# A change to a kernel

A Trainium2 kernel in Tile for eight cores. Each change is traced through the code before it is run; then its result is given, and at the end why.

## The kernel

This version passes the check below.

~~~python
import heapq
import numpy as np
import ml_dtypes
from concourse import mybir
BF = mybir.dt.bfloat16
F32 = mybir.dt.float32
U32 = mybir.dt.uint32
I32 = mybir.dt.int32
ACT = mybir.ActivationFunctionType
OP = mybir.AluOpType
EPS = 1e-5
G = 2
NB = 16
NBG = NB // G
TG = 512 // G
TI = TG // 128
NBLK = 2 * NBG
NEARLY = 3
PREP = 0.75
def input_shard_spec():
    return {"x": (("core_a", "core_b", "hbm"), None, None)}
def _consts():
    p = np.arange(128)
    ident = np.eye(128, dtype=np.float32)
    g16 = np.where((p[:, None] // 16) == np.arange(8)[None, :], 1.0 / 16, 0.0)
    gam = 1.0 - np.exp2(-5.0 - np.arange(8))
    t = np.arange(32)
    d = t[None, :] - t[:, None]
    decay = np.stack([np.where(d >= 0, np.exp(d * np.log(gm)), 0.0) * 0.25 for gm in gam], axis=1)
    decay = np.tile(decay.reshape(32, 256), (4, 1))
    dmask = np.zeros((128, NBLK), np.float32)
    rowoff = np.zeros((128, 1), np.float32)
    for i in range(NBLK):
        r = 32 * (i % 4) + i // 4
        dmask[r, i] = 1.0
        rowoff[r] = 128.0 * (i % 2)
    c1 = np.concatenate([ident, dmask, g16], axis=1).astype(ml_dtypes.bfloat16)
    bmask = ((p[:, None] // 32) % 2 == np.arange(2)[None, :]).astype(np.float32)
    iot = np.stack([2.0 * p, 2.0 * p + 1], axis=1)
    e8 = np.tile(np.arange(8)[None, :], (128, 1))
    cf = np.concatenate([iot, rowoff, np.full((128, 1), EPS), e8, np.full((128, 16), -0.5),
                         np.full((128, 4), 0.5), bmask], axis=1).astype(np.float32)
    return c1, cf, decay.astype(np.float32)
def kernel(tc, ins, outs):
    nc = tc.nc
    V, S, P, T, Y = nc.vector, nc.scalar, nc.gpsimd, nc.tensor, nc.sync
    x, out = ins["x"], outs[0]
    c1n, cfn, dcn = _consts()
    c1d = nc.inline_tensor(c1n, name="c1d")
    dcd = nc.inline_tensor(dcn, name="dcd")
    cfd = nc.inline_tensor(cfn, name="cfd")
    with tc.sbuf_pool(name="w", bufs=1) as wp, tc.sbuf_pool(name="s", bufs=1) as sp, \
            tc.psum_pool(name="pf", bufs=2) as pf, tc.psum_pool(name="pb", bufs=1) as pb, \
            tc.psum_pool(name="po", bufs=2) as po:
        def single(g, shape, dt, name):
            if g == 0:
                return po.tile(shape, dt, name=name, tag="op")
            return pf.tile(shape, dt, name=name, tag="f")
        def double(k, shape, dt, name):
            return pb.tile(shape, dt, name=name, tag=f"h{k % 2}")
        xs = wp.tile([128, NB, 2, 128], BF, name="xs")
        c1 = wp.tile([128, c1n.shape[1]], BF, name="c1")
        decay = wp.tile([128, 8, 32], F32, name="decay")
        cf = wp.tile([128, cfn.shape[1]], F32, name="cf")
        wz = wp.tile([128, 63], BF, name="wz")
        onesb = wp.tile([128, 128], BF, name="onesb")
        wkqg = wp.tile([128, 5, 128], BF, name="wkqg")
        wvi = wp.tile([128, 2, 128], BF, name="wvi")
        vz = [wp.tile([128, TI, 2, 4, 64], BF, name=f"vz{g}") for g in range(G)]
        onesrow = wp.tile([1, 512], BF, name="onesrow")
        o128 = wp.tile([1, 128], BF, name="o128")
        V.memset(wz[:], 0.0)
        V.memset(onesb[:], 1.0)
        V.memset(wkqg[:, 0:4, :], 0.0)
        for g in range(G):
            V.memset(vz[g][:], 0.0)
        V.memset(onesrow[:], 1.0)
        V.memset(o128[:], 1.0 / 128)
        vec = wp.tile([128, 4], BF, name="vec")
        col = lambda n: ins[n].rearrange("(d o) -> d o", o=1)
        S.dma_start(out=c1[:], in_=c1d[:, :])
        S.dma_start(out=wz[:, 31:32], in_=ins["L0_tok_W"].rearrange("o d -> d o"))
        S.dma_start(out=cf[:], in_=cfd[:, :])
        S.preload_act_table(ACT.Gelu_apprx_tanh)
        wqkvg = wp.tile([128, 4, 128], BF, name="wqkvg")
        w1 = wp.tile([128, 8, 512], BF, name="w1")
        for q in range(4):
            Y.dma_start(out=xs[:, 4 * q:4 * q + 4, :, :].rearrange("p b r d -> p b (r d)"),
                        in_=x[4 * q:4 * q + 4].rearrange("b (p r) d -> p b (r d)", r=2))
            if q == 1:
                for i, n in enumerate(["W_K", "W_Q", "W_V", "W_G"]):
                    Y.dma_start(out=wqkvg[:, i, :], in_=ins["L0_attn_" + n][:, :])
        for i, n in enumerate(["L0_ffn_ln_g", "L0_ffn_ln_b", "L0_attn_gn_weight"]):
            P.dma_start(out=vec[:, i:i + 1], in_=col(n))
        b1 = wp.tile([1, 4096], BF, name="b1")
        P.dma_start(out=b1[:], in_=ins["L0_ffn_b1"].rearrange("(o e) h -> o (e h)", o=1))
        P.dma_start(out=decay[:].rearrange("p h t -> p (h t)"), in_=dcd[:, :])
        gnb = wp.tile([1, 128], BF, name="gnb")
        P.dma_start(out=gnb[:], in_=ins["L0_attn_gn_bias"].rearrange("(o d) -> o d", o=1))
        wg = wp.tile([128, 8], BF, name="wg")
        P.dma_start(out=wg[:], in_=ins["L0_ffn_Wg"][:, :])
        b2 = wp.tile([8, 128], BF, name="b2")
        P.dma_start(out=b2[:], in_=ins["L0_ffn_b2"][:, :])
        for q in range(2):
            Y.dma_start(out=w1[:, 4 * q:4 * q + 4, :], in_=ins["L0_ffn_W1"][4 * q:4 * q + 4].rearrange("e d h -> d e h"))
        wo0 = wp.tile([128, 128], BF, name="wo0")
        Y.dma_start(out=wo0[:], in_=ins["L0_attn_W_O"][:, :])
        ogb = wp.tile([128, 2, 128], BF, name="ogb")
        Y.dma_start(out=ogb[:, 0, :], in_=ins["L0_ffn_out_g"].rearrange("(o d) -> o d", o=1).broadcast_to([128, 128]))
        Y.dma_start(out=ogb[:, 1, :], in_=ins["L0_ffn_out_b"].rearrange("(o d) -> o d", o=1).broadcast_to([128, 128]))
        w2 = wp.tile([128, 8, 4, 128], BF, name="w2")
        for q in range(2):
            Y.dma_start(out=w2[:, 4 * q:4 * q + 4].rearrange("p e c d -> p e (c d)"),
                        in_=ins["L0_ffn_W2"][4 * q:4 * q + 4].rearrange("e (p c) d -> p e (c d)", c=4))
        identb, dmask, g16 = c1[:, 0:128], c1[:, 128:128 + NBLK], c1[:, 128 + NBLK:136 + NBLK]
        iot, rowoff, epsc, e8, mh, ph, bmask = (cf[:, 0:2], cf[:, 2:3], cf[:, 3:4], cf[:, 4:12], cf[:, 12:28], cf[:, 28:32],
                                                cf[:, 32:34])
        identf = wp.tile([128, 128], F32, name="identf")
        jcb = wp.tile([128, 128], BF, name="jcb")
        vecf = wp.tile([128, 4], F32, name="vecf")
        mm = wp.tile([128, 128], BF, name="mm")
        lnb128 = wp.tile([128, 1], F32, name="lnb128")
        wgf = wp.tile([128, 8], F32, name="wgf")
        wo = wp.tile([128, 128], BF, name="wo")
        w1p = wp.tile([128, 8, 512], BF, name="w1p")
        lng, lnb, gnw = (vecf[:, i:i + 1] for i in range(3))
        st = [dict() for _ in range(G)]
        def prep_a():
            V.tensor_scalar(out=jcb[:], in0=identb, scalar1=-1.0 / 128, scalar2=None, op0=OP.add)
            P.tensor_copy(out=wvi[:, 1, :], in_=identb)
            P.tensor_copy(out=identf[:], in_=identb)
            P.tensor_copy(out=vecf[:, 0:3], in_=vec[:, 0:3])
            P.tensor_scalar(out=lnb128[:], in0=lnb, scalar1=1.0 / 128, scalar2=None, op0=OP.mult)
            P.tensor_scalar(out=mm[:], in0=jcb[:], scalar1=lng, scalar2=lnb128[:], op0=OP.mult, op1=OP.add)
            P.tensor_copy(out=wgf[:], in_=wg[:])
            P.tensor_scalar(out=wo[:], in0=wo0[:], scalar1=0.5, scalar2=None, op0=OP.mult)
        def centre():
            ps = pf.tile([128, 4, 128], F32, name="wps", tag="f")
            T.matmul(ps[:].rearrange("p a b -> p (a b)"), lhsT=jcb[:], rhs=wqkvg[:].rearrange("p a b -> p (a b)"), start=True, stop=True)
            yield 0.7
            vs = wp.tile([128, 8], F32, name="vs")
            vc = wp.tile([128, 128], F32, name="vc")
            S.copy(out=vc[:], in_=ps[:, 2, :])
            yield 0.3
            V.tensor_reduce(out=vs[:], in_=vc[:].rearrange("p (h k) -> p h k", k=16), axis=mybir.AxisListType.X, op=OP.add)
            yield 0.3
            pr = lambda a: a.rearrange("p (h e k) -> p h e k", e=2, k=16)
            for e in range(2):
                S.copy(out=pr(wkqg[:, e, :])[:, :, e, :], in_=pr(ps[:, 0, :])[:, :, e, :])
            pr2 = lambda a: a.rearrange("p (g r k) -> p g r k", r=2, k=32)
            for r in range(2):
                S.copy(out=pr2(wkqg[:, 2 + r, :])[:, :, r, :], in_=pr2(ps[:, 1, :])[:, :, r, :])
            V.scalar_tensor_tensor(out=wvi[:, 0, :].rearrange("p (h k) -> p h k", k=16),
                                   in0=vs[:].unsqueeze(2).broadcast_to([128, 8, 16]), scalar=-1.0 / 16,
                                   in1=vc[:].rearrange("p (h k) -> p h k", k=16), op0=OP.mult, op1=OP.add)
            yield 0.6
            S.copy(out=wkqg[:, 4, :], in_=ps[:, 3, :])
        def prep_w1(k, es):
            ps = double(k, [128, 2, 512], F32, "w1ps")
            for e in es:
                T.matmul(ps[:, e % 2], lhsT=mm[:], rhs=w1[:, e, :], start=True, stop=False)
                T.matmul(ps[:, e % 2], lhsT=o128[:], rhs=b1[:, 512 * e:512 * e + 512], start=False, stop=True)
                S.copy(out=w1p[:, e, :], in_=ps[:, e % 2])
                yield PREP
        def front(g):
            t, b0, s = str(g), g * NBG, st[g]
            sb = lambda shape, dt, name: sp.tile(shape, dt, name=name + t)
            xT = sb([128, NBG, 2, 128], BF, "xT")
            sc = single(g, [128, 128], F32, "sc")
            tp = []
            for q in range(2):
                tp.append(double(q, [128, 2, 1024], BF, "tp"))
                for bl in range(4):
                    for r in range(2):
                        c = (bl % 2 * 2 + r) * 128
                        T.transpose(tp[q][:, bl // 2, c:c + 128], xs[:, b0 + 4 * q + bl, r, :], identb)
                if q == 0:
                    yield 1.0
                dst = xT[:, 4 * q:4 * q + 4].rearrange("p b r t -> p (b r t)")
                if g == 0:
                    V.tensor_copy(out=dst[:, 0:512], in_=tp[q][:, 0, 0:512])
                else:
                    S.copy(out=dst[:, 0:512], in_=tp[q][:, 0, 0:512])
                S.copy(out=dst[:, 512:1024], in_=tp[q][:, 1, 0:512])
            yield 1.0
            for i in range(NBLK):
                bl, half = i // 2, i % 2
                j, k = i % 4, i // 4
                T.matmul(sc[32 * j:32 * j + 32, :].rearrange("p (t r) -> p r t", r=2), lhsT=wz[:, 31 - k:63 - k],
                         rhs=xT[:, bl, :, 64 * half:64 * half + 64],
                         start=(k == 0), stop=(k == NBLK // 4 - 1), tile_position=(0, 32 * j))
                if i == 7:
                    yield 0.8
            yield 0.5
            m = sb([128, 2, 8], F32, "m")
            idx = sb([128, 2, 8], U32, "idx")
            mr = sb([128, 128], F32, "mr")
            V.max(out=m[:, 0, :], in_=sc[:])
            yield 0.33
            V.match_replace(out=mr[:], in_to_replace=m[:, 0, :], in_values=sc[:], imm_value=-3.0e38)
            yield 0.2
            V.max_index(out=idx[:, 0, :], in_max=m[:, 0, :], in_values=sc[:])
            V.max(out=m[:, 1, :], in_=mr[:])
            yield 0.53
            V.max_index(out=idx[:, 1, :], in_max=m[:, 1, :], in_values=mr[:])
            yield 0.33
            ir = sb([128, NBLK, 16], BF, "ir")
            V.scalar_tensor_tensor(out=ir[:], in0=idx[:].rearrange("p a b -> p (a b)").unsqueeze(1).broadcast_to([128, NBLK, 16]),
                                   scalar=rowoff, in1=dmask.unsqueeze(2).broadcast_to([128, NBLK, 16]), op0=OP.add, op1=OP.mult)
            yield 0.55
            ib = single(g, [128, NBLK * 16], F32, "ib")
            T.matmul(ib[:], lhsT=onesb[:], rhs=ir[:].rearrange("p i j -> p (i j)"), start=True, stop=True)
            yield 0.4
            ibs = sb([128, NBLK * 16], BF, "ibs")
            S.copy(out=ibs[:], in_=ib[:])
            yield 0.42
            oh = sb([128, 2, NBG, 32], BF, "oh")
            for r in range(2):
                V.tensor_scalar(out=oh[:, r].rearrange("p b j -> p (b j)"), in0=ibs[:], scalar1=iot[:, r:r + 1], scalar2=None, op0=OP.is_equal)
            yield 0.55
            hp = single(g, [128, TG], F32, "hp")
            for b in range(NBG):
                for r in range(2):
                    T.matmul(hp[:, 32 * b:32 * b + 32], lhsT=xs[:, b0 + b, r, :], rhs=oh[:, r, b, :], start=(r == 0), stop=(r == 1))
            yield 0.65
            hT = sb([128, TG], BF, "hT")
            S.copy(out=hT[:], in_=hp[:])
            yield 0.45
            hv = []
            for i in range(TI):
                hv.append(single(g, [128, 2, 128], F32, f"hv{i}"))
                T.matmul(hv[i][:].rearrange("p a b -> p (a b)"), lhsT=hT[:, 128 * i:128 * i + 128],
                         rhs=wvi[:].rearrange("p a b -> p (a b)"), start=True, stop=True)
            kq = double(g, [128, 4, TG], F32, "kq")
            for i in (2, 3, 0, 1):
                T.matmul(kq[:, i, :], lhsT=wkqg[:, i, :], rhs=hT[:], start=True, stop=True)
            yield 0.45
            s6 = sb([128, TI, 6], F32, "s6a")
            mv = sb([128, TI, 2], F32, "mva")
            for i in range(TI):
                V.bn_stats(out=s6[:, i, :], in_=hv[i][:, 1, :])
            yield 0.4
            for i in range(TI):
                V.bn_aggr(out=mv[:, i, :], in_=s6[:, i, :])
            kE = sb([128, 2, TG], BF, "kE")
            qT = sb([128, 2, TG], BF, "qT")
            S.copy(out=qT[:], in_=kq[:, 2:4, :])
            S.copy(out=kE[:], in_=kq[:, 0:2, :])
            yield 0.3
            ve = sb([128, TI], F32, "ve")
            r2 = sb([128, TI], F32, "r2")
            rs = sb([128, TI], F32, "rs")
            er = sb([128, TI], F32, "er")
            r2m = sb([128, TI, 2], F32, "r2m")
            V.tensor_scalar(out=ve[:], in0=mv[:, :, 1], scalar1=EPS, scalar2=None, op0=OP.add)
            yield 0.2
            P.tensor_tensor(out=rs[:], in0=ve[:], in1=mh[:, 0:TI], op=OP.pow)
            P.tensor_scalar(out=er[:], in0=ve[:], scalar1=EPS, scalar2=None, op0=OP.mult)
            V.reciprocal(out=r2[:], in_=ve[:])
            yield 0.2
            V.tensor_tensor(out=r2m[:], in0=r2[:].unsqueeze(2).broadcast_to([128, TI, 2]), in1=bmask.unsqueeze(1).broadcast_to([128, TI, 2]), op=OP.mult)
            yield 0.2
            for i in range(TI):
                src = hv[i][:, 0, :].rearrange("p (h e k) -> p h e k", e=2, k=16)
                dst = [vz[g][:, i, r].rearrange("p h (x k) -> p h x k", k=16)[:, :, ::3, :] for r in range(2)]
                for r in range(2):
                    if i == 0:
                        V.tensor_scalar(out=dst[r], in0=src, scalar1=r2m[:, i, r:r + 1], scalar2=None, op0=OP.mult)
                    else:
                        S.activation(out=dst[r], in_=src, func=ACT.Copy, scale=r2m[:, i, r:r + 1])
            pm = sb([128, 2, TI, 2, 2, 32], BF, "pm")
            s_ = double(g, [128, 2, 512], F32, "s_")
            for i in range(TI):
                for r in range(2):
                    for e in range(2):
                        for bl in range(4):
                            for gg in range(2):
                                b, c = 4 * i + bl, 32 * (4 * i + 2 * r + e)
                                T.matmul(s_[32 * bl:32 * bl + 32, gg, c:c + 32], lhsT=kE[64 * gg:64 * gg + 64, e, 32 * b:32 * b + 32],
                                         rhs=qT[64 * gg:64 * gg + 64, r, 32 * b:32 * b + 32], start=True, stop=True,
                                         tile_position=(64 * gg, 32 * bl))
            yield 0.6
            for i in range(TI):
                V.tensor_tensor(out=pm[:, :, i].rearrange("p g r e t -> p g (r e t)"), in0=s_[:, :, 128 * i:128 * i + 128],
                                in1=decay[:].rearrange("p (g h) t -> p g (h t)", g=2), op=OP.mult)
            xa = sb([128, TI, 128], BF, "xa")
            for i in range(TI):
                S.activation(out=xa[:, i, :], in_=hv[i][:, 1, :], func=ACT.Copy, scale=rs[:, i:i + 1])
            yield 0.85
            rp = double(g, [128, 2, 512], F32, "rp")
            for i in range(TI):
                for bp in range(2):
                    for e in range(2):
                        for hp_ in range(4):
                            for g2 in range(2):
                                c = 32 * (2 * i + bp)
                                T.matmul(rp[32 * hp_:32 * hp_ + 32, g2, c:c + 32], lhsT=vz[g][64 * g2:64 * g2 + 64, i, bp, hp_, 32 * e:32 * e + 32],
                                         rhs=pm[64 * g2:64 * g2 + 64, hp_ // 2, i, hp_ % 2, e, :], start=(e == 0), stop=(e == 1),
                                         tile_position=(64 * g2, 32 * hp_))
            R = single(g, [128, TG], BF, "R")
            for i in range(TI):
                T.transpose(R[:, 128 * i:128 * i + 128], xa[:, i, :], identb)
            yield 0.55
            rpv = rp[:, :, 0:128].rearrange("p g (i x) -> p i g x", i=TI)
            shp = lambda a: a.rearrange("p (i g x) -> p i g x", i=TI, g=2)
            sq = sb([128, TG], BF, "sq")
            S.activation(out=shp(sq[:]), in_=rpv, func=ACT.Square)
            yield 0.45
            rgb = single(g, [128, 512], F32, "rgb")
            vr = rgb[:, TG:TG + TI * 8].rearrange("p (i h) -> p i h", i=TI)
            for i in range(TI):
                T.matmul(vr[:, i, :], lhsT=sq[:, 128 * i:128 * i + 128], rhs=g16, start=True, stop=True)
            xaT = sb([128, TG], BF, "xaT")
            S.copy(out=xaT[:], in_=R[:])
            yield 0.35
            vre = sb([128, TI, 8], F32, "vre")
            rgt = sb([128, TI, 8], F32, "rgt")
            ta = sb([128, TI, 8], F32, "ta")
            rc = sb([128, TG], F32, "rc")
            V.tensor_tensor(out=vre[:], in0=vr, in1=er[:].unsqueeze(2).broadcast_to([128, TI, 8]), op=OP.add)
            yield 0.2
            V.tensor_scalar(out=rgt[:].bitcast(I32), in0=vre[:].bitcast(I32), scalar1=-0.5, scalar2=1597463007.0, op0=OP.mult, op1=OP.add)
            gp = single(g, [128, TG], F32, "gp")
            T.matmul(gp[:], lhsT=wkqg[:, 4, :], rhs=xaT[:], start=True, stop=False)
            T.matmul(gp[:], lhsT=gnb[:], rhs=onesrow[:, :TG], start=False, stop=False)
            yield 0.2
            for k in range(2):
                V.tensor_tensor(out=ta[:], in0=rgt[:], in1=rgt[:], op=OP.mult)
                yield 0.21
                V.scalar_tensor_tensor(out=ta[:], in0=ta[:], scalar=-0.5, in1=vre[:], op0=OP.mult, op1=OP.mult)
                yield 0.21
                V.scalar_tensor_tensor(out=rgt[:], in0=ta[:], scalar=1.5, in1=rgt[:], op0=OP.add, op1=OP.mult)
                yield 0.21
            rgx = sb([128, TI, 8, 16], BF, "rgx")
            V.tensor_copy(out=rgx[:], in_=rgt[:].unsqueeze(3).broadcast_to([128, TI, 8, 16]))
            V.tensor_scalar(out=shp(rc[:]), in0=rpv, scalar1=gnw, scalar2=None, op0=OP.mult)
            yield 0.35
            for i in range(TI):
                T.matmul(rgb[:, 128 * i:128 * i + 128], lhsT=rgx[:, i].rearrange("p h k -> p (h k)"), rhs=identb, start=True, stop=True)
            yield 0.4
            nrm = sb([128, TG], BF, "nrm")
            V.tensor_tensor(out=nrm[:], in0=rgb[:, 0:TG], in1=rc[:], op=OP.mult)
            s["free"] = True
            yield 0.5
            T.matmul(gp[:], lhsT=identb, rhs=nrm[:], start=False, stop=True)
            yield 0.4
            th = sb([128, TG], F32, "th")
            S.activation(out=th[:], in_=gp[:], func=ACT.Tanh, scale=0.5)
            yield 0.42
            sil = sb([128, TG], BF, "sil")
            V.scalar_tensor_tensor(out=sil[:], in0=th[:], scalar=1.0, in1=gp[:], op0=OP.add, op1=OP.mult)
            h2 = single(g, [128, TI, 128], F32, "h2")
            yield 0.5
            for i in range(TI):
                T.matmul(h2[:, i, :], lhsT=sil[:, i::TI], rhs=wo[:], start=True, stop=False)
                T.matmul(h2[:, i, :], lhsT=hT[:, i::TI], rhs=identb, start=False, stop=True)
            yield 0.6
            s6 = sb([128, TI, 6], F32, "s6b")
            mv2 = sb([128, TI, 2], F32, "mvb")
            for i in range(TI):
                V.bn_stats(out=s6[:, i, :], in_=h2[:, i, :])
            yield 0.4
            for i in range(TI):
                V.bn_aggr(out=mv2[:, i, :], in_=s6[:, i, :])
            yield 0.3
            v2 = sb([128, TI], F32, "v2")
            rz = sb([128, TI], F32, "rz")
            q = sb([128, TI], F32, "q")
            rho = sb([128, TI], F32, "rho")
            V.tensor_scalar(out=v2[:], in0=mv2[:, :, 1], scalar1=1.0 + EPS, scalar2=EPS * EPS, op0=OP.mult, op1=OP.add)
            yield 0.2
            P.tensor_tensor(out=rz[:], in0=v2[:], in1=mh[:, 0:TI], op=OP.pow)
            V.tensor_scalar(out=q[:], in0=mv2[:, :, 1], scalar1=EPS, scalar2=None, op0=OP.add)
            h2b = sb([128, TI, 128], F32, "h2b")
            V.tensor_tensor(out=h2b[:], in0=h2[:], in1=ogb[:, 1, :].unsqueeze(1).broadcast_to([128, TI, 128]), op=OP.add)
            V.reciprocal(out=q[:], in_=q[:])
            yield 0.9
            z = sb([128, TI, 128], F32, "z")
            zp = single(g, [128, TG], F32, "zp")
            for i in range(TI):
                V.tensor_scalar(out=z[:, i, :], in0=h2[:, i, :], scalar1=mv2[:, i, 0:1], scalar2=rz[:, i:i + 1], op0=OP.subtract, op1=OP.mult)
                yield 0.35
                T.transpose(zp[:, 128 * i:128 * i + 128], z[:, i, :], identf)
            yield 0.5
            zT = sb([128, TG], BF, "zT")
            S.activation(out=zT[:], in_=zp[:], func=ACT.Copy, bias=1.0)
            s["zT"] = zT
            yield 0.3
            xnT = sb([128, TG], F32, "xnT")
            V.tensor_scalar(out=xnT[:], in0=zp[:], scalar1=lng, scalar2=lnb, op0=OP.mult, op1=OP.add)
            V.tensor_tensor(out=q[:], in0=q[:], in1=v2[:], op=OP.mult)
            P.tensor_tensor(out=rho[:], in0=q[:], in1=ph[:, 0:TI], op=OP.pow)
            acc = sb([128, TI, 128], F32, "acc")
            for i in range(TI):
                P.tensor_scalar(out=acc[:, i, :], in0=z[:, i, :], scalar1=rho[:, i:i + 1], scalar2=None, op0=OP.mult)
            yield 0.6
            lp = single(g, [128, TI, 8], F32, "lp")
            for i in range(TI):
                T.matmul(lp[:, i, :], lhsT=xnT[:, 128 * i:128 * i + 128], rhs=wgf[:], start=True, stop=True)
            yield 0.6
            lg = sb([128, TI, 8], F32, "lg")
            V.tensor_copy(out=lg[:], in_=lp[:])
            yield 0.21
            mx = sb([128, TI, 8], F32, "mx")
            mi = sb([128, TI, 8], U32, "mi")
            for i in range(TI):
                V.max(out=mx[:, i, :], in_=lg[:, i, :])
            yield 0.29
            dl = sb([128, TI, 2], F32, "dl")
            V.tensor_tensor(out=dl[:], in0=mx[:, :, 0:2], in1=mx[:, :, 0:2][:, :, ::-1], op=OP.subtract)
            for i in range(TI):
                V.max_index(out=mi[:, i, :], in_max=mx[:, i, :], in_values=lg[:, i, :])
            yield 0.2
            cn = sb([128, TI, 2], F32, "cn")
            S.activation(out=cn[:], in_=dl[:], func=ACT.Tanh, scale=0.5)
            ee = sb([128, TI, 2, 8], F32, "ee")
            cw = sb([128, TI, 8], F32, "cw")
            cq = sb([128, TI, 2], F32, "cq")
            for k in range(2):
                V.tensor_tensor(out=ee[:, :, k, :], in0=e8.unsqueeze(1).broadcast_to([128, TI, 8]),
                                in1=mi[:, :, k:k + 1].broadcast_to([128, TI, 8]), op=OP.is_equal)
            yield 0.3
            V.tensor_scalar(out=cq[:], in0=cn[:], scalar1=0.5, scalar2=0.5, op0=OP.mult, op1=OP.add)
            yield 0.2
            V.tensor_tensor(out=ee[:], in0=ee[:], in1=cq[:].unsqueeze(3).broadcast_to([128, TI, 2, 8]), op=OP.mult)
            yield 0.25
            V.tensor_tensor(out=cw[:], in0=ee[:, :, 0, :], in1=ee[:, :, 1, :], op=OP.add)
            yield 0.3
            cp = single(g, [8, TG], F32, "cp")
            for i in range(TI):
                T.transpose(cp[:, 128 * i:128 * i + 128], cw[:, i, :], identf)
            yield 0.5
            cT = sb([8, TG], BF, "cT")
            V.tensor_copy(out=cT[:], in_=cp[:])
            yield 0.5
            bp_ = single(g, [128, TI, 128], F32, "bp")
            for i in range(TI):
                T.matmul(bp_[:, i, :], lhsT=cT[:, 128 * i:128 * i + 128], rhs=b2[:], start=True, stop=True)
            yield 0.45
            V.tensor_tensor(out=acc[:], in0=acc[:], in1=bp_[:], op=OP.add)
            s.update(cw=cw, acc=acc, h2b=h2b)
        def moe():
            items = [(g, e) for g in range(G) for e in range(8)]
            hbs = {}
            def up(k):
                g, e = items[k]
                hb = hbs[k] = sp.tile([128, 4, TG], BF, name="hb", tag="hb", bufs=4)
                ps = double(k, [128, 4, TG], F32, "hps")
                for c in range(4):
                    T.matmul(ps[:, c, :], lhsT=w1p[:, e, c::4], rhs=st[g]["zT"][:], start=True, stop=True)
                S.activation(out=hb[:], in_=ps[:], func=ACT.Gelu_apprx_tanh)
            for k in range(len(items) + 2):
                if k < len(items):
                    while "zT" not in st[items[k][0]]:
                        yield 0.1
                    up(k)
                if k >= 2:
                    g, e = items[k - 2]
                    s = st[g]
                    while "cw" not in s:
                        yield 0.1
                    op_ = po.tile([128, TI, 128], F32, name="op", tag="op")
                    for i in range(TI):
                        for c in range(4):
                            T.matmul(op_[:, i, :], lhsT=hbs[k - 2][:, c, 128 * i:128 * i + 128], rhs=w2[:, e, c, :], start=(c == 0), stop=(c == 3))
                    yield 0.3
                    for i in range(TI):
                        V.scalar_tensor_tensor(out=s["acc"][:, i, :], in0=op_[:, i, :], scalar=s["cw"][:, i, e:e + 1], in1=s["acc"][:, i, :], op0=OP.mult, op1=OP.add)
                    if e == 7:
                        s["done"] = True
                    yield 0.75
                else:
                    yield 0.6
        def finish(g):
            s = st[g]
            while "done" not in s:
                yield 0.1
            t = str(g)
            acc, h2b = s["acc"], s["h2b"]
            s6 = sp.tile([128, TI, 6], F32, name="s6c" + t)
            mv3 = sp.tile([128, TI, 2], F32, name="mvc" + t)
            for i in range(TI):
                V.bn_stats(out=s6[:, i, :], in_=acc[:, i, :])
            yield 0.5
            for i in range(TI):
                V.bn_aggr(out=mv3[:, i, :], in_=s6[:, i, :])
            yield 0.5
            r3 = sp.tile([128, TI], F32, name="r3" + t)
            if g == G - 1:
                S.activation(out=r3[:], in_=mv3[:, :, 1], func=ACT.Abs_reciprocal_sqrt, bias=epsc, scale=1.0)
            else:
                V.tensor_scalar(out=r3[:], in0=mv3[:, :, 1], scalar1=EPS, scalar2=None, op0=OP.add)
                P.tensor_tensor(out=r3[:], in0=r3[:], in1=mh[:, 0:TI], op=OP.pow)
            u = sp.tile([128, TI, 128], F32, name="u" + t)
            o = sp.tile([128, TI, 128], BF, name="o" + t)
            for i in range(TI):
                V.scalar_tensor_tensor(out=u[:, i, :], in0=acc[:, i, :], scalar=mv3[:, i, 0:1], in1=ogb[:, 0, :], op0=OP.subtract, op1=OP.mult)
                yield 0.5
            yield 0.5
            for i in range(TI):
                V.scalar_tensor_tensor(out=o[:, i, :], in0=u[:, i, :], scalar=r3[:, i:i + 1], in1=h2b[:, i, :], op0=OP.mult, op1=OP.add)
                yield 0.5
            s["o"] = o
        def prep_late():
            while "free" not in st[0]:
                yield 0.1
            yield from prep_w1(0, range(NEARLY, 8))
        def start_moe():
            while "zT" not in st[0]:
                yield 0.1
            yield 0.2
            yield from moe()
        prep_a()
        heap = []
        for k, (t0, gen) in enumerate([(11.6, front(0)), (13.8, centre()), (14.4, front(1)), (17.6, prep_w1(1, range(NEARLY))),
                                       (17.6, prep_late()), (17.6, start_moe()), (30.0, finish(0)), (30.0, finish(1))]):
            heapq.heappush(heap, (t0, k, gen))
        engines = {mybir.EngineType.PE, mybir.EngineType.DVE, mybir.EngineType.Activation, mybir.EngineType.Pool}
        with tc.manual_schedule(engines=engines):
            while heap:
                t0, k, gen = heapq.heappop(heap)
                try:
                    heapq.heappush(heap, (t0 + next(gen), k, gen))
                except StopIteration:
                    pass
        ev = [wp.tile([128, 8, TI * 128], BF, name=f"every{g}") for g in range(G)]
        orow = out.rearrange("b t d -> (b t) d").rearrange("(r g p i) d -> g p r (i d)", r=8, g=G, p=128)
        with tc.collective(replica_groups=[list(range(8))], shared_outs=[e[:] for e in ev], sems=G) as cc:
            sems = cc.sems
            for g in range(G):
                cc.remote_dma_broadcast_einops(ev[g][:], st[g]["o"][:].rearrange("p i d -> p (i d)"), remote_sem=sems[g], repeat="R p f -> S p R f")
            for g in range(G):
                cc.wait_inc(sems[g], 16, acquire=[ev[g][:]])
                Y.dma_start(out=orow[g], in_=ev[g][:])
~~~

## The check

Each version is built for the chip and then run in the instruction-level simulator with its race detector on. The run must end, and the outputs must be finite and agree with the reference within bounds. A version can fail by a data race, a semaphore race, a deadlock, NaN or inf, wrong values, a read of memory that it has not written, or a refusal by the build. The simulator fills memory that was never written with NaN and refuses most reads of bytes that still belong to an earlier tile. Tile gives a tile its slot at its first write; tiles of one tag take their slots in the order in which the code first writes them, while other ready work may be reordered; a deadlock over slots is found when the kernel is built. The race detector takes semaphore waits and drains, with what follows from them, as order. Queue order serves between TensorE's matmuls and transposes, except in the row-tile case below; on another engine it does not order a compute instruction's write after an earlier compute instruction's read, whatever the distance. It also counts as data races, when nothing orders them, two engines on one PSUM bank and 32-partition quadrant, reads included; two matmuls from different row tiles of one tiling mode into one bank and quadrant; and two Pool instructions in which different Q7 cores both read or both write the same 16 partitions, the cores being counted from each operand's start partition. A wait on an engine's compute instruction covers its earlier compute instructions. Most reads of SBUF or PSUM bytes last written under another tensor's name are refused, padding included.

## Change 1, to the kernel above

~~~diff
--- before.py
+++ after.py
@@ -15,8 +15,8 @@
 TG = 512 // G
 TI = TG // 128
 NBLK = 2 * NBG
-NEARLY = 3
-PREP = 0.75
+NEARLY = 8
+PREP = 0.85
 def input_shard_spec():
     return {"x": (("core_a", "core_b", "hbm"), None, None)}
 def _consts():
@@ -78,37 +78,40 @@
         V.memset(o128[:], 1.0 / 128)
         vec = wp.tile([128, 4], BF, name="vec")
         col = lambda n: ins[n].rearrange("(d o) -> d o", o=1)
-        S.dma_start(out=c1[:], in_=c1d[:, :])
-        S.dma_start(out=wz[:, 31:32], in_=ins["L0_tok_W"].rearrange("o d -> d o"))
-        S.dma_start(out=cf[:], in_=cfd[:, :])
-        S.preload_act_table(ACT.Gelu_apprx_tanh)
         wqkvg = wp.tile([128, 4, 128], BF, name="wqkvg")
         w1 = wp.tile([128, 8, 512], BF, name="w1")
-        for q in range(4):
+        b1 = wp.tile([1, 4096], BF, name="b1")
+        gnb = wp.tile([1, 128], BF, name="gnb")
+        wg = wp.tile([128, 8], BF, name="wg")
+        b2 = wp.tile([8, 128], BF, name="b2")
+        wo0 = wp.tile([128, 128], BF, name="wo0")
+        ogb = wp.tile([128, 2, 128], BF, name="ogb")
+        w2 = wp.tile([128, 8, 4, 128], BF, name="w2")
+        def load_x(q):
             Y.dma_start(out=xs[:, 4 * q:4 * q + 4, :, :].rearrange("p b r d -> p b (r d)"),
                         in_=x[4 * q:4 * q + 4].rearrange("b (p r) d -> p b (r d)", r=2))
-            if q == 1:
-                for i, n in enumerate(["W_K", "W_Q", "W_V", "W_G"]):
-                    Y.dma_start(out=wqkvg[:, i, :], in_=ins["L0_attn_" + n][:, :])
+        S.dma_start(out=c1[:], in_=c1d[:, :])
+        load_x(0)
+        load_x(1)
         for i, n in enumerate(["L0_ffn_ln_g", "L0_ffn_ln_b", "L0_attn_gn_weight"]):
             P.dma_start(out=vec[:, i:i + 1], in_=col(n))
-        b1 = wp.tile([1, 4096], BF, name="b1")
-        P.dma_start(out=b1[:], in_=ins["L0_ffn_b1"].rearrange("(o e) h -> o (e h)", o=1))
-        P.dma_start(out=decay[:].rearrange("p h t -> p (h t)"), in_=dcd[:, :])
-        gnb = wp.tile([1, 128], BF, name="gnb")
-        P.dma_start(out=gnb[:], in_=ins["L0_attn_gn_bias"].rearrange("(o d) -> o d", o=1))
-        wg = wp.tile([128, 8], BF, name="wg")
-        P.dma_start(out=wg[:], in_=ins["L0_ffn_Wg"][:, :])
-        b2 = wp.tile([8, 128], BF, name="b2")
-        P.dma_start(out=b2[:], in_=ins["L0_ffn_b2"][:, :])
+        S.dma_start(out=wz[:, 31:32], in_=ins["L0_tok_W"].rearrange("o d -> d o"))
+        S.dma_start(out=b1[:], in_=ins["L0_ffn_b1"].rearrange("(o e) h -> o (e h)", o=1))
+        S.preload_act_table(ACT.Gelu_apprx_tanh)
+        for i, n in enumerate(["W_K", "W_Q", "W_V", "W_G"]):
+            P.dma_start(out=wqkvg[:, i, :], in_=ins["L0_attn_" + n][:, :])
         for q in range(2):
             Y.dma_start(out=w1[:, 4 * q:4 * q + 4, :], in_=ins["L0_ffn_W1"][4 * q:4 * q + 4].rearrange("e d h -> d e h"))
-        wo0 = wp.tile([128, 128], BF, name="wo0")
+        Y.dma_start(out=cf[:], in_=cfd[:, :])
+        load_x(2)
+        load_x(3)
+        P.dma_start(out=decay[:].rearrange("p h t -> p (h t)"), in_=dcd[:, :])
+        P.dma_start(out=gnb[:], in_=ins["L0_attn_gn_bias"].rearrange("(o d) -> o d", o=1))
+        P.dma_start(out=wg[:], in_=ins["L0_ffn_Wg"][:, :])
+        P.dma_start(out=b2[:], in_=ins["L0_ffn_b2"][:, :])
         Y.dma_start(out=wo0[:], in_=ins["L0_attn_W_O"][:, :])
-        ogb = wp.tile([128, 2, 128], BF, name="ogb")
         Y.dma_start(out=ogb[:, 0, :], in_=ins["L0_ffn_out_g"].rearrange("(o d) -> o d", o=1).broadcast_to([128, 128]))
         Y.dma_start(out=ogb[:, 1, :], in_=ins["L0_ffn_out_b"].rearrange("(o d) -> o d", o=1).broadcast_to([128, 128]))
-        w2 = wp.tile([128, 8, 4, 128], BF, name="w2")
         for q in range(2):
             Y.dma_start(out=w2[:, 4 * q:4 * q + 4].rearrange("p e c d -> p e (c d)"),
                         in_=ins["L0_ffn_W2"][4 * q:4 * q + 4].rearrange("e (p c) d -> p e (c d)", c=4))
@@ -127,11 +130,13 @@
         st = [dict() for _ in range(G)]
         def prep_a():
             V.tensor_scalar(out=jcb[:], in0=identb, scalar1=-1.0 / 128, scalar2=None, op0=OP.add)
-            P.tensor_copy(out=wvi[:, 1, :], in_=identb)
-            P.tensor_copy(out=identf[:], in_=identb)
+            yield 1.5
             P.tensor_copy(out=vecf[:, 0:3], in_=vec[:, 0:3])
             P.tensor_scalar(out=lnb128[:], in0=lnb, scalar1=1.0 / 128, scalar2=None, op0=OP.mult)
             P.tensor_scalar(out=mm[:], in0=jcb[:], scalar1=lng, scalar2=lnb128[:], op0=OP.mult, op1=OP.add)
+            P.tensor_copy(out=wvi[:, 1, :], in_=identb)
+            P.tensor_copy(out=identf[:], in_=identb)
+            yield 10.0
             P.tensor_copy(out=wgf[:], in_=wg[:])
             P.tensor_scalar(out=wo[:], in0=wo0[:], scalar1=0.5, scalar2=None, op0=OP.mult)
         def centre():
@@ -156,17 +161,17 @@
             yield 0.6
             S.copy(out=wkqg[:, 4, :], in_=ps[:, 3, :])
         def prep_w1(k, es):
-            ps = double(k, [128, 2, 512], F32, "w1ps")
             for e in es:
-                T.matmul(ps[:, e % 2], lhsT=mm[:], rhs=w1[:, e, :], start=True, stop=False)
-                T.matmul(ps[:, e % 2], lhsT=o128[:], rhs=b1[:, 512 * e:512 * e + 512], start=False, stop=True)
-                S.copy(out=w1p[:, e, :], in_=ps[:, e % 2])
-                yield PREP
+                ps = single(k, [128, 512], F32, "w1ps")
+                for j in range(0, 512, 256):
+                    T.matmul(ps[:, j:j + 256], lhsT=mm[:], rhs=w1[:, e, j:j + 256], start=True, stop=False)
+                    T.matmul(ps[:, j:j + 256], lhsT=o128[:], rhs=b1[:, 512 * e + j:512 * e + j + 256], start=False, stop=True)
+                    yield PREP / 2
+                S.copy(out=w1p[:, e, :], in_=ps[:])
         def front(g):
             t, b0, s = str(g), g * NBG, st[g]
             sb = lambda shape, dt, name: sp.tile(shape, dt, name=name + t)
             xT = sb([128, NBG, 2, 128], BF, "xT")
-            sc = single(g, [128, 128], F32, "sc")
             tp = []
             for q in range(2):
                 tp.append(double(q, [128, 2, 1024], BF, "tp"))
@@ -183,6 +188,7 @@
                     S.copy(out=dst[:, 0:512], in_=tp[q][:, 0, 0:512])
                 S.copy(out=dst[:, 512:1024], in_=tp[q][:, 1, 0:512])
             yield 1.0
+            sc = single(g, [128, 128], F32, "sc")
             for i in range(NBLK):
                 bl, half = i // 2, i % 2
                 j, k = i % 4, i // 4
@@ -510,9 +516,8 @@
                 yield 0.1
             yield 0.2
             yield from moe()
-        prep_a()
         heap = []
-        for k, (t0, gen) in enumerate([(11.6, front(0)), (13.8, centre()), (14.4, front(1)), (17.6, prep_w1(1, range(NEARLY))),
+        for k, (t0, gen) in enumerate([(11.5, prep_a()), (11.6, front(0)), (15.5, centre()), (15.3, prep_w1(1, range(NEARLY))), (17.3, front(1)),
                                        (17.6, prep_late()), (17.6, start_moe()), (30.0, finish(0)), (30.0, finish(1))]):
             heapq.heappush(heap, (t0, k, gen))
         engines = {mybir.EngineType.PE, mybir.EngineType.DVE, mybir.EngineType.Activation, mybir.EngineType.Pool}
~~~

### Trace

1. Hunks in order.
 - Constants: `NEARLY` 3→8, `PREP` 0.75→0.85.
 - Loads: `b1`, `gnb`, `wg`, `b2`, `wo0`, `ogb`, `w2` are declared earlier. `load_x` issues the four `xs` pieces. `b1` moves to the ScalarE queue, `cf` to the Sync queue, `wqkvg` to the Pool queue.
 - `prep_a` becomes a generator with `yield 1.5` and `yield 10.0`; two Pool copies move down.
 - `prep_w1`: a [128,512] F32 tile per expert from `single(k, ...)`, written in two 256-column halves.
 - `front`: `sc = single(...)` moves below the transposes.
 - Heap: `prep_a` enters at 11.5, `centre` moves to 15.5, `prep_w1(1, ...)` to 15.3, `front(1)` to 17.3.

2. Loads. Every tile that was loaded still has one load with the same slices: `xs` q=0..3, `wqkvg` i=0..3, `w1` and `w2` in two halves, `vec` three columns, `wz[:, 31:32]`, `b1`, `cf`, `c1`, `decay`, `gnb`, `wg`, `b2`, `wo0`, `ogb`. `wz[:, 31:32]` still follows `V.memset(wz[:], 0.0)` in the code, so Tile orders that write after write. None of these copies casts or transposes (tiles and sources keep their old pairing), so moving `b1` off Pool, or `wqkvg` onto it, needs no engine-specific feature. All DMAs are traced ahead of their readers, and none waits on compute in the scheduled block.

3. Does a reader of `prep_a`'s results come before its writer in heap order? `jcb` is written at 11.5. The next part runs at 13.0: `vecf`, `lnb128`, `mm`, `wvi[:, 1, :]`, `identf`. The last runs at 23.0: `wgf`, `wo`.
 - `centre` reads `jcb` at 15.5.
 - `prep_w1` reads `mm` at 15.3.
 - Summing `front(0)`'s yields from 11.6: `sc` matmuls 13.6, `max` 14.9, `ib` 16.84, `ibs` 17.24, `hp` 18.21, `hT` 18.86, `hv` and `kq` 19.31, `qT`/`kE` 20.16, `s_` 21.06, `rp` 22.51, `rc` 25.52, `h2` 28.09, `zT` 31.69.
 
 So `wvi` is read at 19.31, after 13.0 and after `centre`'s half at 16.8. `wo` is read at 28.09, after 23.0. `identf` is needed around 30.5 and `wgf` at 32.59. `wkqg` is filled at 16.8 and 17.4, before 19.31. The late-written `wo`, the tightest of the new delays, still has five units of margin.

4. The `prep_w1` bank arithmetic. [128,512] F32 is 2 KiB, one bank. For j=0: `start=True, stop=False` with `mm`, then `start=False, stop=True` with `o128`. Only after that does j=256 use `start=True`. The Trainium skill's PSUM page says such a start clears written-bits over the entire bank but leaves data in place. Does that damage the first half? Its accumulation is already complete, nothing adds to columns 0..255 afterwards, and `S.copy(out=w1p[:, e, :], in_=ps[:])` reads the data only. The second half's bias matmul adds onto bits its own first matmul set. Shapes fit: lhsT [128,128] and [1,128], rhs [128,256] and [1,256]; b1's last slice is 3840..4095 of 4096.

5. The yields inside `prep_w1` let other matmuls in between the halves. Those write other tiles, and two live tiles never share a bank, so they cannot clear these bits.

6. Slots of tag "f" (two). Now `w1ps`, `wps` and all of `front(1)`'s singles share them. Call the expert tiles W0..W7: We is first written at 15.3+0.85e and copied out at 16.15+0.85e, the copy being emitted just before W(e+1)'s first write.
 - First trips: W0 at 15.3, `wps` at 15.5. W0 is copied at 16.15, then W1 takes its place. `wps` has readers at 16.2, 16.8 and 17.4; W2 starts at 17.0 after W1's copy. Two live at most.
 - Middle: `front(1)` runs 5.7 after `front(0)`, so its `sc` is first written at 19.3 and last read by `max_index` at 21.13. At 19.3 only W4 (18.7 to 19.55) is live; W5 and W6 follow their predecessors' copies. Two live.
 - Last: W7 goes from 21.25 to 22.1. `ib` of `front(1)` is at 22.54, after `sc` and W7 are finished.

 The trace order is thus itself a feasible execution with two slots.

7. Would a stricter alternating slot choice deadlock? W6 at 20.4 could then wait for `sc`'s last read at 21.13. The remaining `sc` matmuls are at 20.1, ahead of W6 on TensorE. The VectorE work between 20.4 and 21.13 (`front(0)`'s `ve`, `r2`, `r2m`, `vz` and `front(1)`'s `max` and `match_replace`) reads `hv` from 19.31 or `sc`, and nothing TensorE issues after W6. W2 waiting on `wps` likewise depends only on the ScalarE copy at 17.4, with `ibs` at 17.24 fed by a matmul at 16.84. No cycle arises there either.

8. Slots h0 and h1 (one each), since `front(1)` moved by 2.9. Its `tp[0]` takes h0 at 17.3 and is copied at 18.3; `front(0)`'s `kq` takes h0 at 19.31. Its `tp[1]` takes h1 at 18.3 and is copied at once. Then `kq`, `s_`, `rp` of `front(1)` use h1 at 25.01, 26.76 and 28.21, with `rp` last read by `rc` at 31.22. `moe` writes h0 at about 31.9 and h1 at about 32.5. The order holds; the removed h1 use by `prep_w1` only relaxes it.

9. Tag "op": `front(0)` keeps its start of 11.6, and `moe` opens `op_` only once `cw` is set at 36.39, after `bp`'s read. `prep_late` iterates `range(8, 8)` and allocates nothing. `w1p` is complete at 22.1, before `up(0)`. `front(1)` sets `zT` at 37.39 and `cw` at 42.09; `moe` needs them at about 42.7 and 44.8, and polls in any case. `hb` has at most three live of four.

10. Races. ScalarE reads a W bank only after both halves, and the next tile's first write to a reused bank follows the release. `wps` is read by ScalarE alone. The Pool sequence `vecf`, `lnb128`, `mm` is ordered by Tile's tracked dependencies, and all its operands start at partition 0, so the cores line up. Moving `sc`'s `tile()` call changes nothing, because the slot comes at first write.

11. Weighing: SBUF tiles are unchanged, and PSUM remains 2+4+2 banks. The riskiest new access is `w1ps` in the two-slot "f" tag beside `wps` and `sc`. It is closed by `S.copy(out=w1p[:, e, :], in_=ps[:])` standing before the next expert's first write. No fault was found; the version is expected to pass.

Verdict before the run: it passes the check (chance of passing: 90 in 100).

### Result

The version passed the check.

## Why change 1 passed

A near version deadlocked:

~~~text
concourse.bass_interp.DeadlockException: Deadlock detected!
Tile tp_300 (needed by I-301, InstMatmult from kernel.py::182) is waiting for a slot of tag 'h1' of pool 'pb' (bufs=1); all of that tag's slots are held by w1ps_226.
If the tiles on a line above must be live at the same time, raise bufs= for their tag or give some of them another tag.
Core 0, ins I-302, InstMatmult from kernel.py::182 deadlocked waiting for instruction I-301, InstMatmult from kernel.py::182 to start in instruction I-302
Core 0, ins I-303, InstMatmult from kernel.py::182 deadlocked waiting for instruction I-302, InstMatmult from kernel.py::182 to start in instruction I-303
[cut]
~~~

From that version to this one:

~~~diff
--- before.py
+++ after.py
@@ -162,16 +162,15 @@
             S.copy(out=wkqg[:, 4, :], in_=ps[:, 3, :])
         def prep_w1(k, es):
-            ps = double(k, [128, 2, 512], F32, "w1ps")
             for e in es:
+                ps = single(k, [128, 512], F32, "w1ps")
                 for j in range(0, 512, 256):
-                    T.matmul(ps[:, e % 2, j:j + 256], lhsT=mm[:], rhs=w1[:, e, j:j + 256], start=True, stop=False)
-                    T.matmul(ps[:, e % 2, j:j + 256], lhsT=o128[:], rhs=b1[:, 512 * e + j:512 * e + j + 256], start=False, stop=True)
+                    T.matmul(ps[:, j:j + 256], lhsT=mm[:], rhs=w1[:, e, j:j + 256], start=True, stop=False)
+                    T.matmul(ps[:, j:j + 256], lhsT=o128[:], rhs=b1[:, 512 * e + j:512 * e + j + 256], start=False, stop=True)
                     yield PREP / 2
-                S.copy(out=w1p[:, e, :], in_=ps[:, e % 2])
+                S.copy(out=w1p[:, e, :], in_=ps[:])
         def front(g):
             t, b0, s = str(g), g * NBG, st[g]
             sb = lambda shape, dt, name: sp.tile(shape, dt, name=name + t)
             xT = sb([128, NBG, 2, 128], BF, "xT")
-            sc = single(g, [128, 128], F32, "sc")
             tp = []
             for q in range(2):
@@ -190,4 +189,5 @@
                 S.copy(out=dst[:, 512:1024], in_=tp[q][:, 1, 0:512])
             yield 1.0
+            sc = single(g, [128, 128], F32, "sc")
             for i in range(NBLK):
                 bl, half = i // 2, i % 2
~~~

The easiest place to break is `prep_w1`: with `NEARLY = 8` it runs from about 15.3 to 22.1 on the heap, across `front(1)`'s transposes at 17.3 and 18.3.

In the near version `ps = double(k, [128, 2, 512], F32, "w1ps")` stood before the expert loop. One tile then held tag `h1` (bufs=1) until the last expert's copy. The message names exactly that: `tp_300` waits for `h1`, held by `w1ps_226`. `tp_300` is `front(1)`'s q=1 tile, allocated by `double(q, ...)`: only q=1 takes `h1`, and `front(0)`'s q=1 tile is first written at 12.6, before `w1ps`. Its transposes stand in the `manual_schedule` order ahead of the later experts' matmuls, which the holder still needs before release. The two wait on each other. The lock-up comes from the code's order and the message; the slot rule is that a tile keeps its slot until its last accessor.

Here `ps = single(k, [128, 512], F32, "w1ps")` is inside the loop, with tag `f` (bufs=2). Each expert's tile is finished by `S.copy(out=w1p[:, e, :], in_=ps[:])` before the next expert's first write. So at most one is open beside `wps` or `front(1)`'s `sc`, and `h1` is free for `tp`.

Splitting each bank into two halves is safe because the first half's sum is complete before the second `start=True`.

On a chip. No chip run of this version is shown, and a pass in the simulator leaves that open.

The trace in hindsight. Steps 6 to 8 decided it: `w1ps` fits the two `f` slots beside `wps` and `sc`, and its departure from `h1` "only relaxes it". They did not say that holding one `h1` tile over eight experts would lock up.

Step 3 is false in "the tightest of the new delays": `mm` is written at 13.0 and read at 15.3, a margin of 2.3, against 5.09 for `wo`. Its "around 30.5" for `identf` is loose: the first read is the `zp` transpose at 30.84. The other recounted times hold, among them W7 at 21.25 to 22.1 and `ib` at 22.54.

For `b1`, step 2's claim that the moved loads do not cast rests on a source dtype that is not printed; the pass settles that the build accepts `b1` on the ScalarE queue. The pass settles that the slot choice this build made does not deadlock; whether it was step 7's alternating one is not shown.

To carry over. When a preparation loop is stretched across another generator's work under a manual order, check whether its PSUM tile is allocated per trip or held over the loop, and whether a tile of the same single-slot tag is first written in between.
